# A change to a kernel

A Trainium2 kernel in raw Bass. Each change is traced through the code before it is run; then its result is given, and at the end why.

## The inputs

The reference program's inputs, by name, type and shape:

~~~text
L0_attn_x: float32 [2, 1024, 128]
L0_attn_Wq: float32 [128, 128]
L0_attn_Wk: float32 [8, 128]
L0_attn_Wv: float32 [8, 128]
L0_ffn_router_w: float32 [8, 128]
L0_ffn_router_b: float32 [8]
L0_ffn_gate_w: float32 [8, 128, 256]
L0_ffn_up_w: float32 [8, 128, 256]
L0_ffn_down_w: float32 [8, 256, 128]
L1_attn_Wq: float32 [256, 128]
L1_attn_Wk: float32 [256, 128]
L1_attn_Wv: float32 [1024, 128]
L1_attn_Wo: float32 [128, 1024]
L1_attn_g_weight: float32 [64]
L1_ffn_w_gate: int32 [384, 128]
L1_ffn_w_up: int32 [384, 128]
L1_ffn_w_down: int32 [128, 384]
~~~

## The kernel

This version passes the check below. Parts that the changes do not touch are left out, as marked.

~~~python
from contextlib import ExitStack
import numpy as np
import concourse.bass as bass
from concourse import mybir
F32, F32R, BF16, I32 = mybir.dt.float32, mybir.dt.float32r, mybir.dt.bfloat16, mybir.dt.int32
ALU = mybir.AluOpType
ACT = mybir.ActivationFunctionType
AX = mybir.AxisListType
P = 128
BATCH, SEQ = 2, 1024
TOKENS = BATCH * SEQ
TILES = TOKENS // P
CH = 512
# ... lines 14 to 46 left out
class Norm:
    def __init__(self, nc, ctx, tag, buf):
        self.nc, self.b = nc, buf
        sem = lambda n: ctx.enter_context(nc.semaphore(f"{tag}_{n}"))
# ... lines 51 to 95 left out
    def tensor(self, pe, c, banks):
# ... lines 97 to 99 left out
        for k in range(TPC):
            t = TPC * c + k
            pe.wait_ge(self.normed, t + 1)
            mm = nc.tensor.transpose(banks[c % 2][:, P * k:P * (k + 1)], b["xn"][:, t % (2 * TPC), :], b["ident"][:])
# ... lines 104 to 116 left out
class Router:
# ... lines 118 to 156 left out
    def vector_shift(self, dve, part, bank):
# ... lines 158 to 163 left out
        self.chained(dve, v.tensor_reduce(narrow["max"], small["logit"], axis=AX.X, op=ALU.max))
        v.tensor_tensor(small["logit"], small["logit"], wide("max"), ALU.subtract).then_inc(self.s_shift, 1)
    def vector_first(self, dve, part):
# ... lines 167 to 170 left out
        self.chained(dve, v.tensor_reduce(narrow["sum"], small["prob"], axis=AX.X, op=ALU.add))
        self.chained(dve, v.reciprocal(narrow["inv"], narrow["sum"]))
        self.chained(dve, v.tensor_tensor(small["prob"], small["prob"], wide("inv"), ALU.mult))
        self.chained(dve, v.tensor_reduce(narrow["p1"], small["prob"], axis=AX.X, op=ALU.max))
        self.chained(dve, v.tensor_tensor(small["mark"], small["prob"], wide("p1"), ALU.is_equal))
        self.chained(dve, v.tensor_tensor(small["mark"], small["mark"], per_tile(self.rank), ALU.mult))
        self.chained(dve, v.tensor_reduce(narrow["first"], small["mark"], axis=AX.X, op=ALU.max))
        self.chained(dve, v.tensor_tensor(small["sel1"], small["mark"], wide("first"), ALU.is_equal))
    def vector_second(self, dve, part):
# ... lines 180 to 183 left out
        self.chained(dve, v.tensor_reduce(narrow["p2"], small["rest"], axis=AX.X, op=ALU.max))
        self.chained(dve, v.tensor_tensor(small["mark"], small["rest"], wide("p2"), ALU.is_equal))
        self.chained(dve, v.tensor_tensor(small["mark"], small["mark"], per_tile(self.rank), ALU.mult))
        self.chained(dve, v.tensor_reduce(narrow["first"], small["mark"], axis=AX.X, op=ALU.max))
# ... lines 188 to 233 left out
        bt, half, c, which = self.place(m)
# ... lines 235 to 257 left out
        _, half, c, which = self.place(m)
# ... lines 259 to 273 left out
        bt, half, kt = self.place(n)
        token, column = SEQ * bt + P * kt, CH * half
        for i, (xp, wp) in enumerate(((0, 0), (0, 1), (1, 0))):
            mm = self.nc.tensor.matmul(bank[:, :], self.tokens[:, xp, token:token + P], self.weights[:, wp, column:column + CH],
                                       start=(i == 0), stop=(i == 2))
        mm.then_inc(self.s_v, 1)
    def vector_copy(self, dve, n, bank):
        dve.wait_ge(self.s_v, n + 1)
        self.nc.vector.tensor_copy(self.tiles[self.place(n)[2]], bank[:, :]).then_inc(self.s_vcopy, 1)
def build(nc, x_in, wq0, wq0_first, wk0, wv0, marks0, rw, rb, gate_w, up_w, down_w, wqk1, wv1, wo1, g1, wg2, wu2, wd2, out):
    ctx = ExitStack()
    with ctx:
        def sb(name, shape, dt=F32):
            return ctx.enter_context(nc.sbuf_tensor(name, shape, dt))
        def sem(name):
            return ctx.enter_context(nc.semaphore(name))
        b = {
            "x": sb("x", [P, TILES, P]), "xnT": sb("xnT", [P, TOKENS]), "xn": sb("xn", [P, 2 * TPC, P]),
            "bn": sb("bn", [P, TILES, 6]), "mv": sb("mv", [P, TILES, 2]), "logv": sb("logv", [P, TILES]),
            "rstd": sb("rstd", [P, TILES]), "eps": sb("eps", [P, 1]), "ident": sb("ident", [P, P]),
            "one": sb("one", [P, 1]),
        }
        x, xnT = b["x"], b["xnT"]
        ident, ident16 = b["ident"], sb("ident16", [P, P], BF16)
        banks = [ctx.enter_context(nc.psum_tensor(f"bank{i}", [P, CH], F32)) for i in range(4)]
        pair_banks = [ctx.enter_context(nc.psum_tensor(f"pair{i}", [P, 2, CH], F32)) for i in range(2)]
        norms = [Norm(nc, ctx, f"n{n}", b) for n in range(4)]
        w_down = sb("w_down", [P, 2, FH, P])
        wo1_sb = sb("wo1_sb", [P, PAIRS, P])
        wv_parts, wqk_parts = sb("wv_parts", [P, 2, H1 * DV1], F32R), sb("wqk_parts", [P, 2, 2, 2, P], F32R)
        tokens = sb("tokens", [P, 2, TOKENS], F32R)
        first_arena = sb("first_arena", [P, 2 * HALF * SEQ], BF16)
        b["parts"] = sb("parts", [P, 2, 3, CH], BF16)
        g_sb = sb("g_sb", [P, 1])
        tri, means = sb("tri", [P, P]), sb("means", [P, P], F32R)
        s_masks = sem("s_masks")
        s_hid, s_acc = sem("s_e_hid"), sem("s_e_acc")
        s_added, s_log = sem("s_a_added"), sem("s_a_log")
        ints = sb("ints", [P, 3, HID], I32)
        probs = sb("probs", [P, 4, 2, CH])
        w_out = ints[:, 2, :].bitcast(F32)
        s_scaled = sem("s_scaled")
        work = sb("work", [P, 8 * CH])
        s_x = [sem(f"s_x{c}") for c in range(CHUNKS)]
        s_w0, s_w1, s_w2 = sem("s_w0"), sem("s_w1"), sem("s_w2")
        s_exp_w, s_exp_d, s_gu = [sem("s_exp_w0"), sem("s_exp_w1")], [sem("s_exp_d0"), sem("s_exp_d1")], sem("s_e_gu")
        x_dram = x_in.rearrange("(t p) d -> p t d", p=P)
        def gate_up_loads(e, slot):
            return [(w_up[:, slot, 0, :], gate_w[e, :, :], s_exp_w[slot]),
                    (w_up[:, slot, 1, :], up_w[e, :, :], s_exp_w[slot])]
        def down_load(e, slot):
            return (w_down[:, slot, :, :], down_w[e, :, :, :].rearrange("f p d -> p f d"), s_exp_d[slot])
        norm_banks = [pair_banks[0][:, 0, :], pair_banks[1][:, 0, :]]
        first_layer = ExitStack()
        operands = Operands(nc, sem, first_arena, first_arena, b["parts"], [work[:, CH * n:CH * (n + 1)] for n in (6, 7)],
                            wqk_parts, tokens)
        late_value = sb("late_value", [P, CH])
        values = Values(nc, sem, tokens, wv_parts, [xnT[:, CH * n:CH * (n + 1)] for n in range(4)]
                        + [work[:, CH * n:CH * (n + 1)] for n in range(3, 6)] + [late_value[:, :]])
        def sb_first(name, shape, dt=F32):
            return first_layer.enter_context(nc.sbuf_tensor(name, shape, dt))
        w_up = sb_first("w_up", [P, 2, 2, DFF0])
        wv1_sb, wqk1_sb = sb_first("wv1_sb", [P, H1 * DV1]), sb_first("wqk1_sb", [P, 2, 2, P])
        router = Router(nc, sem, sb_first, xnT, norms[1])
        split = SplitOperands(nc, sem, sb_first, xnT, norms[1])
        attention0 = first_attention(nc, ctx, sb_first, sem, b, norms, norm_banks, banks, pair_banks, split,
                        router, w_up, s_exp_w, s_gu, probs, work, ident16, first_arena,
                        s_x, s_w0, x_dram, wq0, wq0_first, wk0, wv0, marks0,
                        [(router.weights[:], rw, router.s_loaded), (router.bias[:], rb.to_broadcast([P, EXPERTS]), router.s_loaded)]
                        + gate_up_loads(0, 0) + gate_up_loads(1, 1) + [down_load(0, 0), down_load(1, 1)])
        mixture = experts(nc, ctx, sb_first, sem, b, tri, means, s_masks, s_w1, s_hid, s_acc, values, tokens, wv1_sb, wqk1_sb, wv_parts, wqk_parts, norms, norm_banks, banks, pair_banks, split, operands, router, s_gu, work, w_up, w_down, s_exp_w, s_exp_d, attention0[6],
                gate_up_loads, down_load,
                [(wqk1_sb[:], wqk1, s_w1), (wv1_sb[:], wv1, s_w1),
                 (wo1_sb[:], wo1, s_w1), (g_sb[0:DV1, :], g1, s_w1), (g_sb[DV1:P, :], g1, s_w1),
                 (ints[:, 0, :], wg2, s_w2), (ints[:, 1, :], wu2, s_w2), (ints[:, 2, :], wd2.rearrange("p j d -> p (j d)"), s_w2)])
        first_layer.close()
        second_arena = sb("second_arena", [P, 2 * HALF * SEQ], BF16)
        operands.arenas[1] = second_arena[0:STACK, :].rearrange("r (s h n) -> r s h n", s=2, h=HALF)
        y_sb = sb("y_sb", [P, PAIRS, SEQ])
        w_int = sb("w_int", [P, 2, 2, HID], F32R)
# ... lines 354 to 359 stand in the diff
                attention0[0](sp)
                mixture[0](sp)
                attention1[0](sp)
                dense[0](sp)
# ... lines 364 to 369 stand in the diff
            def _(pe):
                attention0[2](pe)
# ... lines 372 to 377 stand in the diff
                mixture[3](act)
                attention1[3](act)
                dense[3](act)
            @block.vector
            def _(dve):
                attention0[4](dve)
                mixture[4](dve)
                attention1[4](dve)
                dense[4](dve)
def first_attention(nc, ctx, sb, sem, b, norms, norm_banks, banks, pair_banks, split_ops, router, w_up,
                    s_exp_w, s_gu, probs, work, ident16, arena,
                    s_x, s_w0, x_dram, wq0, wq0_first, wk0, wv0, marks0, later_loads):
    x, xnT, ident = b["x"], b["xnT"], b["ident"]
    q_op = arena[:, :].rearrange("r (u s n) -> r u s n", u=UNITS, s=SLOTS)
    q_first = sb("q_first", [P, SLOTS, CH], BF16)
    first_high, first_middle = sb("first_high", [P, SLOTS, CH], BF16), sb("first_middle", [P, SLOTS, CH], BF16)
    q_parts = b["parts"]
    k_op = sb("k_op", [P, TOKENS], BF16)
    k_high, k_middle = sb("k_high", [P, CH], BF16), sb("k_middle", [P, CH], BF16)
    v_op = sb("v_op", [P, TILES, 32])
    wq_sb, wq_first, wk_sb, wv_sb = sb("wq0_sb", [P, P]), sb("wq0_first_sb", [P, SLOTS, P]), sb("wk0_sb", [P, P]), sb("wv0_sb", [P, DH0])
    marks = sb("marks0_sb", [P, 5])
    k_rest, q_rest = work[:, 0:CH], work[:, CH:2 * CH]
    first_rest = [work[:, CH * (4 + s):CH * (5 + s)] for s in range(SLOTS)]
    tops = sb("tops", [P, UNITS, TPC, HG])
    neg_rest = sb("neg_rest", [P, TPC, HG])
    neg_parts = sb("neg_parts", [P, TPC, HEAD_TILES, MARKS, SLOTS], BF16)
    neg_t = sb("neg_t", [MARKS * HG, CH], BF16)
    pv_sb = work[:, 2 * CH:3 * CH]
    recip = sb("recip", [P, TPC, HG])
    ratio = work[:, 3 * CH:4 * CH].rearrange("p (t h d) -> p t h d", t=TPC, h=HG)[:, :, :, 0:DH0]
    norm, next_norm = norms[0], norms[1]
    s_const = sem("s_const")
    s_fproj, s_fhi, s_frest, s_fmid, s_first = (sem(f"s_f_{n}") for n in ("proj", "hi", "rest", "mid", "op"))
    s_qproj, s_qhi, s_qrest, s_qmid, s_qlo = (sem(f"s_q_{n}") for n in ("proj", "hi", "rest", "mid", "lo"))
    s_copied = [sem(f"s_copied{c}") for c in range(CHUNKS)]
    s_kproj, s_khi, s_krest, s_kmid, s_k = (sem(f"s_k_{n}") for n in ("proj", "hi", "rest", "mid", "op"))
    s_vproj, s_v = sem("s_vproj"), sem("s_v")
    s_mx, s_red = sem("s_mx"), sem("s_red")
    s_nhi, s_nrest, s_nmid, s_nparts = (sem(f"s_n_{n}") for n in ("hi", "rest", "mid", "parts"))
    s_nt, s_ncopied, s_ndma = sem("s_nt"), sem("s_ncopied"), sem("s_ndma")
    s_sc, s_exp, s_pv, s_pvcopy = sem("s_sc"), sem("s_exp"), sem("s_pv"), sem("s_pvcopy")
    s_recip, s_added = sem("s_recip"), sem("s_added")
    s_qcopy, s_kcopy, s_kmask = sem("s_qcopy"), sem("s_kcopy"), sem("s_k_mask")
    MAXES = TPC * HG
    EXPS = HG * KT
    NDMA = 16 * HEAD_TILES
    SETS = [(r, n) for r in range(HEAD_TILES) for n in range(len(PRODUCTS0))]
    COPIES = 16 * len(SETS)
    EARLY = 8
    FIRST_HEADS = (0, 2, 1, 3)
    ITEM_HEADS = (2, 0, 3, 1)
    NEXT_LOGITS = {1: 0, 2: 1, 3: 2}
    NEXT_RSTD, NEXT_EXP = 5, 4
    next_logits = pair_banks[1][:, 1, :]
    NORM_UNIT = {0: 2, 1: 3}
    MIDDLE = {0: ("query", 1), 1: ("turn", 2), 2: ("turn", 3), 3: ("query", 2), 4: ("key", 2), 5: ("key", 3),
              6: ("value", 1), 7: ("query", 3)}
    COPY_UNIT = {1: 1, 4: 2, 8: 3}
    TASK_AT, NEG_AT, OUTPUT_AFTER = 4, 6, 5
    score_banks = (banks[0], banks[1], banks[3])
    ring = []
    for u in range(UNITS):
        for kt in range(KT):
            if kt == TASK_AT and u in MIDDLE:
                ring.append(("task", u))
            if kt == NEG_AT and u + 1 < UNITS:
                ring.append(("negated", u + 1))
            ring += [("score", EXPS * u + HG * kt + h) for h in range(HG)]
    turn_of = {entry: e for e, entry in enumerate(ring)}
    def ring_bank(kind, n):
        return score_banks[turn_of[kind, n] % len(score_banks)]
    def turn_of_maximum(n):
        u, k = divmod(n - MAXES - EARLY, MAXES)
        return n + max(0, u - 1) + (1 if u >= 1 and k > OUTPUT_AFTER else 0)
    def turn_of_output(u):
        if u >= UNITS - 2:
            return MAXES * UNITS + u
        return turn_of_maximum(MAXES * (u + 2) + EARLY + OUTPUT_AFTER) + 1
    def output_bank(u):
        return banks[2][:, :] if u == UNITS - 1 else pair_banks[turn_of_output(u) % 2][:, 1, :]
# ... lines 459 to 467 left out
    def tensor(pe):
# ... lines 469 to 484 left out
        def maximum(n, half):
# ... lines 486 to 495 left out
            mm = nc.tensor.matmul(pair_banks[turn_of_maximum(n) % 2][:, half, :], query_rows(u, h, MROW)[:, P * t:P * (t + 1)],
# ... lines 497 to 499 left out
        def wait_for_bank(kind, n):
            turn = turn_of[kind, n] - len(score_banks)
# ... lines 502 to 554 left out
        def outputs(u):
# ... lines 556 to 558 left out
            for t in range(TPC):
                mm = nc.tensor.transpose(output_bank(u)[:, P * t:P * (t + 1)], pv_sb[:, P * t:P * (t + 1)], ident[:])
# ... lines 561 to 629 left out
    def tensor_last(pe):
        pe.wait_ge(s_pvcopy, UNITS)
        for t in range(TPC):
            mm = nc.tensor.transpose(output_bank(UNITS - 1)[:, P * t:P * (t + 1)], pv_sb[:, P * t:P * (t + 1)], ident[:])
# ... lines 634 to 742 left out
    def vector(dve):
# ... lines 744 to 764 left out
        def reduce(n):
# ... lines 766 to 768 left out
            nc.vector.tensor_reduce(tops[:, u, t, h:h + 1], pair_banks[turn % 2][:, :, :], axis=AX.XY,
# ... lines 770 to 835 left out
    def gpsimd(pool):
# ... lines 837 to 885 left out
        nc.gpsimd.memset(ident[:], 0.0).then_inc(s_const, 1)
        nc.gpsimd.memset(b["eps"][:], LN_EPS).then_inc(s_const, 1)
        pool.wait_ge(s_const, 2)
        nc.gpsimd.affine_select(out=ident[:], in_=ident[:], compare_op=ALU.not_equal, fill=1.0, base=0,
                                pattern=[[-1, P]], channel_multiplier=1).then_inc(s_const, 1)
        nc.gpsimd.memset(v_op[:], 0.0).then_inc(s_const, 1)
        pool.wait_ge(s_const, 4)
        nc.gpsimd.tensor_copy(ident16[:], ident[:]).then_inc(s_const, 1)
# ... lines 894 to 945 left out
def experts(nc, ctx, sb, sem, b, tri, means, s_masks, s_w1, s_hid, s_acc, values, tokens, wv_raw, wqk_raw, wv_parts, wqk_parts, norms, norm_banks, banks, pair_banks, split, operands, router, s_gu, work,
# ... lines 947 to 975 left out
    def make_masks(pool):
# ... lines 977 to 979 left out
        nc.gpsimd.affine_select(out=tri[:], in_=tri[:], compare_op=ALU.is_ge, fill=0.0, base=0,
                                pattern=[[1, P]], channel_multiplier=-1).then_inc(s_masks, 1)
# ... lines 982 to 1003 left out
    def tensor(pe, last_outputs):
        def gate_up(k, f):
# ... lines 1006 to 1013 left out
            for m in range(2):
                for n, (wp, xp) in enumerate(((0, 0), (0, 1), (1, 0))):
                    mm = nc.tensor.matmul(pair_banks[f][:, m, :], split.w[:, v % 2, wp, DFF0 * m + P * f:DFF0 * m + P * (f + 1)],
# ... lines 1017 to 1058 left out
    def scalar(act):
        for k in range(STEPS):
            for f in range(FH):
# ... lines 1062 to 1065 left out
                nc.scalar.activation(silu[:, f, :], pair_banks[f][:, 0, :], ACT.Silu).then_inc(s_silu, 1)
# ... lines 1067 to 1085 left out
    def vector(dve):
        v = nc.vector
        def product(k, f):
# ... lines 1089 to 1092 left out
            v.tensor_tensor(hidden[:, k % 2, f, :], silu[:, f, :], pair_banks[f][:, 1, :], ALU.mult).then_inc(s_hid, 1)
# ... lines 1094 to 1140 left out
def second_attention(nc, ctx, sb, sem, b, norms, norm_banks, banks, pair_banks, operands, probs, work,
# ... lines 1142 to 1207 left out
    def tensor(pe):
# ... lines 1209 to 1231 left out
        def scores(g, i):
# ... lines 1233 to 1239 left out
            for h in range(2):
                head = (g % GROUP_PAIRS) * 2 + h
                mm = nc.tensor.matmul(pair_banks[i % 2][:, h, q0:CH], op[:, 1, head, P * kt:P * (kt + 1)],
# ... lines 1243 to 1311 left out
    def scalar(act):
        def square(g, i):
# ... lines 1314 to 1318 left out
            nc.scalar.activation(probs[:, i % 4, :, q0:CH], pair_banks[i % 2][:, :, q0:CH], ACT.Square,
# ... lines 1320 to 1458 left out
def feed_forward(nc, ctx, sb, sem, b, norms, norm_banks, banks, pair_banks, probs, w_int, w_out, x_ffn, s_scaled, s_added, s_log, out):
# ... lines 1460 to 1473 left out
    def gate_up(pe, c, j):
# ... lines 1475 to 1477 left out
        for m in range(2):
            for n, (wp, xp) in enumerate(((0, 0), (0, 1), (1, 0))):
                mm = nc.tensor.matmul(pair_banks[i % 2][:, m, :], w_int[:, wp, m, P * j:P * (j + 1)],
# ... lines 1481 to 1514 left out
    def silu_of(act, i):
# ... lines 1516 to 1518 left out
        nc.scalar.activation(silu[:, i % 2, :], pair_banks[i % 2][:, 0, :], ACT.Silu, scale=QSCALE).then_inc(s_silu, 1)
# ... lines 1520 to 1529 left out
    def product(dve, i):
# ... lines 1531 to 1534 left out
        nc.vector.tensor_tensor(hidden[:, c % 2, j, :], silu[:, i % 2, :], pair_banks[i % 2][:, 1, :],
# ... lines 1536 to 1559 left out
def kernel(L0_attn_x, L0_attn_Wq, L0_attn_Wk, L0_attn_Wv, L0_ffn_router_w, L0_ffn_router_b, L0_ffn_gate_w,
# ... lines 1561 to 1578 left out
    arrays = {
# ... lines 1580 to 1583 left out
        "wqk1": np.stack(by_feature1, axis=1), "wv1": L1_attn_Wv.T,
# ... lines 1585 to 1589 left out
    aps = [nc.dram_tensor(name, a.shape, mybir.dt.from_np(a.dtype), kind="ExternalInput").ap() for name, a in arrays.items()]
    aps.append(nc.dram_tensor("out", (TOKENS, P), F32, kind="ExternalOutput").ap())
# ... lines 1592 to 1594 left out
~~~

## The check

Each version is built for the chip and then run in the instruction-level simulator with its race detector on. The run must end, and the outputs must be finite and agree with the reference within bounds. A version can fail by a data race, a semaphore race, a deadlock, NaN or inf, wrong values, a read of memory that it has not written, or a refusal by the build. The simulator fills memory that was never written with NaN and refuses most reads of bytes that still belong to an earlier tile.

## Change 1, to the kernel above

~~~diff
--- before.py
+++ after.py
@@ -354,6 +354,9 @@
         dense = feed_forward(nc, ctx, sb, sem, b, norms, norm_banks, banks, pair_banks, probs, w_int, w_out, tokens, s_scaled, s_added, s_log, out)
         attention1 = second_attention(nc, ctx, sb, sem, b, norms, norm_banks, banks, pair_banks, operands, probs, work,
                          values, wo1_sb, g_sb, s_w1, y_sb, ints, w_int, w_out, tokens, s_w2, s_scaled, tri, means, s_masks, s_hid, s_acc, s_added, s_log, w_down, dense[5])
+        t_idx = sb("t_idx", [P, 8], I32)
+        s_t, s_t2, s_t3 = sem("s_t"), sem("s_t2"), sem("s_t3")
+        scratch = nc.dram_tensor("t_scratch", (256, P), F32, kind="Internal").ap()
         with nc.Block() as block:
             @block.sync
             def _(sp):
@@ -364,6 +367,12 @@
             @block.gpsimd
             def _(pool):
                 attention0[1](pool)
+                nc.gpsimd.iota(t_idx[:, 0:1], [[0, 1]], base=0, channel_multiplier=1).then_inc(s_t, 1)
+                pool.wait_ge(s_t, 1)
+                nc.gpsimd.indirect_dma_start(scratch[:, :], bass.IndirectOffsetOnAxis(ap=t_idx[:, 0:1], axis=0), ident[:, :], None).then_inc(s_t2, 16)
+                pool.wait_ge(s_t2, 16)
+                nc.gpsimd.indirect_dma_start(ident[:, :], None, scratch[:, :], bass.IndirectOffsetOnAxis(ap=t_idx[:, 0:1], axis=0)).then_inc(s_t3, 16)
+                pool.wait_ge(s_t3, 16)
                 mixture[1](pool)
                 attention1[1](pool)
             @block.tensor
@@ -372,6 +381,9 @@
                 mixture[2](pe, attention0[5])
                 attention1[2](pe)
                 dense[2](pe)
+                pe.wait_ge(s_t3, 16)
+                e = pe.value_load(t_idx[0:1, 0:1], min_val=0, max_val=7)
+                nc.tensor.matmul(pair_banks[0][:, 0, 0:128], ident[:], x[:, bass.DynSlice(e, 1), :], start=True, stop=True).then_inc(s_t, 1)
             @block.scalar
             def _(act):
                 attention0[3](act)
~~~

### Trace

1. Hunks, in order.
 - Hunk 1 adds `t_idx` ([P, 8] I32, 32 bytes per partition), semaphores `s_t`, `s_t2`, `s_t3`, and a DRAM tensor `scratch` of 256 rows by 128 F32.
 - Hunk 2, Pool queue, between `attention0[1](pool)` and `mixture[1](pool)`: iota into `t_idx[:, 0:1]`, a scatter `ident` -> `scratch`, a gather `scratch` -> `ident`, each followed by a Pool wait.
 - Hunk 3, PE queue, after `dense[2](pe)`: a wait on `s_t3`, a `value_load` of `t_idx[0:1, 0:1]`, and a matmul of `ident` with `x[:, DynSlice(e, 1), :]` into `pair_banks[0][:, 0, 0:128]`, incrementing `s_t`.

2. Indices. The iota has pattern `[[0, 1]]`, base 0 and channel multiplier 1, so partition p holds p: 0, 1, ..., 64, ..., 127. Does the scatter stay inside `scratch` with unique rows? Rows 0 to 127 of 256 are named once each, which also meets the Trainium skill's DMA warning against repeated scatter indices. The gather reads exactly rows 0 to 127, all written. Rows 128 to 255 are never read.

3. Semaphores. `s_t` goes 0 to 1 at the iota and Pool waits for 1 before the scatter. Could the matmul's `.then_inc(s_t, 1)` meet that wait instead? It stands behind `pe.wait_ge(s_t3, 16)`, and `s_t3` rises only from the gather, issued after the `s_t` wait; it can only take `s_t` to 2. `s_t2` and `s_t3` each receive a single 16 and are waited at 16, the full count. No cycle appears: Pool waits only on its own operations.

4. The scatter as a reader of `ident`. `ident` is written by a memset and by `affine_select`, which raises `s_const` and precedes `pool.wait_ge(s_const, 4)`. Four increments come before that wait, the third being the select, so the values are complete before the scatter. The gather follows `pool.wait_ge(s_t2, 16)`, so both the scatter's read of `ident` and its write of `scratch` have finished.

5. The gather as a writer of `ident`. Who else reads those bytes? PE does: `nc.tensor.transpose(banks[c % 2]..., b["xn"]..., b["ident"][:])` in `Norm.tensor`, with `b["ident"]` the same tensor; `outputs(u)` with `ident[:]`; and `tensor_last`, again with `ident[:]`, four times for t = 0 to 3. There are four `Norm` objects.

6. Does a printed wait put those reads before the gather or after it? For "after", PE would need a wait following the gather's completion. The only `s_t3` wait on PE comes after `dense[2](pe)`, behind all these transposes. `tensor_last` waits on `s_pvcopy`, and `Norm.tensor` on `self.normed`. For "before", Pool would have to wait for PE's last transpose of the stage before the gather. The four added Pool lines ahead of it wait only on `s_t` and `s_t2`. Waits inside `attention0[1]` are left out, so an incidental ordering through them cannot be excluded.

7. Several trips. First norm chunk, c = 0: its transposes are probably well before the gather. A middle one: `NORM_UNIT` places chunks of the next norm in units 2 and 3 of the first attention, and "turn" tasks follow. Last: `tensor_last` reads `ident` after `s_pvcopy` reaches UNITS. `mixture[1](pool)` starts only after `s_t3`, so PE work fed by it would be ordered, but nothing printed makes the transposes at the end of the first attention wait for it. The gather rewrites identical numbers, so values would hardly change, yet a DMA write and a PE read of the same bytes remain unordered.

8. The tail on PE. `value_load` gives 0, from `t_idx` ordered through `s_t` and `s_t3`; a slice index up to 7 is inside the 16 tiles. Both matmul operands are F32, with 128 output columns in one bank. Could it meet a late read of pair bank 0 by `silu_of`, or a late write of `x`? The closing lines of the feed-forward are left out; that stays open.

9. Weighing. Indices, counts and operands hold. The earliest fault is the gather into `ident` against PE transposes, with no ordering printed; the tail matmul on pair bank 0 and `x` is a later, weaker candidate. The race detector is expected to report a data race on `ident`, with a pass remaining only if unseen Pool and PE waits happen to separate them.

Verdict before the run: it fails with a data race (chance of passing: 13 in 100).

### Result

The version failed with a data race.

~~~text
RaceCondition: Single-core race (core 0)
WRITE(ident) without proper synchronization with prior op READ(ident) which is PE instruction #2114, but this WRITE is only synchronized with PE instructions through #2050. The current op is SDMA packets on SWDGE queue 0 (qPoolDynamic) engines 0,1,2,3,4,5,6,7,8,9,10,11,12,13,14,15 (#1 on engine 0).
Prior Instruction I-4789 :  PE Matmult wait:S[n1_normed]>=8 out=[dt.float32@pair1_set+384:[[1024, 128], [1, 128]]] in=[dt.float32@ident_set:[[128, 128], [1, 128]], dt.float32@xn_set+896:[[1024, 128], [1, 128]]] start_tensor_calc=True stop_tensor_calc=True is_transpose=True tile_size=(128, 128) tile_position=(0, 0)  update:S[n1_turned]++1
Current Instruction I-675 :  PL DMACopy out=[dt.float32@ident_set:[[128, 128], [1, 128]]] in=[dt.float32@t_scratch_set:[[128, 256], [1, 128]], dt.int32@t_idx_set:[[8, 128], [1, 1]], R[Pool_last_index_673]] queue=qPoolDynamic mode=Copy oob_is_err=True cce_op=AluOpType.bypass single_packet=False ant_dge_precooked=False  update:S[s_t3]+=16
~~~

## Trying a fix

Steps 5 to 7 found this fault. The write is the gather raising `s_t3`; PE #2114 is a `Norm.tensor` transpose waiting `n1_normed` >= 8, and Pool covers PE only through #2050. Later PE reads of `ident` need ordering too, so the round trip belongs after them all.

~~~diff
--- before.py
+++ after.py
@@ -357,4 +357,5 @@
         t_idx = sb("t_idx", [P, 8], I32)
         s_t, s_t2, s_t3 = sem("s_t"), sem("s_t2"), sem("s_t3")
+        s_t4 = sem("s_t4")
         scratch = nc.dram_tensor("t_scratch", (256, P), F32, kind="Internal").ap()
         with nc.Block() as block:
@@ -368,4 +369,7 @@
             def _(pool):
                 attention0[1](pool)
+                mixture[1](pool)
+                attention1[1](pool)
+                pool.wait_ge(s_t4, 1)
                 nc.gpsimd.iota(t_idx[:, 0:1], [[0, 1]], base=0, channel_multiplier=1).then_inc(s_t, 1)
                 pool.wait_ge(s_t, 1)
@@ -374,6 +378,4 @@
                 nc.gpsimd.indirect_dma_start(ident[:, :], None, scratch[:, :], bass.IndirectOffsetOnAxis(ap=t_idx[:, 0:1], axis=0)).then_inc(s_t3, 16)
                 pool.wait_ge(s_t3, 16)
-                mixture[1](pool)
-                attention1[1](pool)
             @block.tensor
             def _(pe):
@@ -382,4 +384,5 @@
                 attention1[2](pe)
                 dense[2](pe)
+                nc.tensor.matmul(pair_banks[0][:, 0, 0:128], ident[:], ident[:], start=True, stop=True).then_inc(s_t4, 1)
                 pe.wait_ge(s_t3, 16)
                 e = pe.value_load(t_idx[0:1, 0:1], min_val=0, max_val=7)
~~~

A matmul after `dense[2](pe)` raises `s_t4` behind every earlier PE read of `ident`; Pool waits for it before the round trip, and the last matmul waits for `s_t3`. No wait cycle is printed, and no SBUF is added. The risk is the tail: both matmuls write pair bank 0, and the last reads `x`, while left-out feed-forward lines must order DVE and scalar uses. That and one extra semaphore keep the chance below certain. Chance of passing: 77 in 100.

The patched version passed the check.

The run confirms that no race is left on `ident` and that the tail matmul passes too, a risk that the forecast left open; the patched version was not run on a chip. The patch cures the fault, with somewhat more order than needed: Pool waits for PE's whole program up to `dense[2](pe)`. What keeps both tail matmuls clear of the feed-forward's uses of pair bank 0 stands in left-out lines, so for that the pass is the only evidence. It gives up the overlap of the round trip with the later stages and adds a matmul and `s_t4`.

## Why change 1 failed

The rule comes from the message: a write must be ordered after each earlier read of the same bytes, on whatever engine the read runs. The added waits on `s_t` and `s_t2` concern the iota and the scatter, so neither holds the gather behind a PE transpose.

In the passing kernel, the printed Pool writes to `ident` come only during setup, so PE's later reads met no new write.

Row p is scattered to p and gathered back uncast, so the code writes identical F32 bytes. A chip would likely compute the same values. The ordering is absent there too, and a gather of different data could do harm.

The trace in hindsight. One sentence of step 7 does not fit the printed code: `MIDDLE` is keyed by unit and puts its "turn" tasks at units 1 and 2, so they do not follow units 2 and 3, and no printed line ties `NORM_UNIT` to the next norm. The verdict did not rest on it. Steps 5 to 7 decided it. The result bears on step 6's open doubt: waits in left-out parts of `attention0[1]` likely order the earlier PE work that the message counts as covered, but they do not reach the transpose that it names.

Step 7's "probably well before the gather" for c = 0 was a guess; the named read is in chunk 1 of `n1`. Step 8's doubt about the tail matmul rested on left-out lines. The patched version keeps that matmul and its `value_load` after `dense[2](pe)`, and the check reported nothing on pair bank 0 or `x`.

To carry over. When a change adds a write into a constant buffer set up once at the start, list every other reader, on whatever engine, find what that orders the write after each earlier read, and the one that orders each later read after the write; identical bytes do not satisfy the race detector.
